# A change to a kernel

A Trainium2 kernel in raw Bass for eight cores. Each change is traced through the code before it is run; then its result is given, and at the end why.

## The inputs

From the reference program:

~~~python
kernel_name = 'mk_recurrent_d2_jaxref_1024_1cded3'
~~~

The reference program's inputs, by name, type and shape, before any split over the cores:

~~~text
L0_attn_x: float32 [8, 2048, 1024]
L0_attn_Wq: float32 [16, 64, 1024]
L0_attn_bq: float32 [16, 64]
L0_attn_Wk: float32 [16, 64, 1024]
L0_attn_bk: float32 [16, 64]
L0_attn_Wv: float32 [16, 64, 1024]
L0_attn_bv: float32 [16, 64]
L0_ffn_w_gate: float32 [2816, 1024]
L0_ffn_w_up: float32 [2816, 1024]
L0_ffn_w_down: float32 [1024, 2816]
L1_attn_norm_w: float32 [1024]
L1_attn_A_w: float32 [1024, 1024]
L1_attn_A_b: float32 [1024]
L1_attn_B_w: float32 [1024, 1024]
L1_attn_C_w: float32 [1024, 1024]
L1_attn_D_w: float32 [1024, 1024]
L1_attn_out_w: float32 [1024, 1024]
L1_attn_out_b: float32 [1024]
L1_ffn_norm_weight: float32 [1024]
L1_ffn_gate_w: float32 [8, 1024]
L1_ffn_w1: float32 [8, 2048, 1024]
L1_ffn_b1: float32 [8, 2048]
L1_ffn_w2: float32 [8, 1024, 2048]
L1_ffn_b2: float32 [8, 1024]
~~~

## The kernel

This version passes the check below. Parts that the changes do not touch are left out, as marked.

~~~python
import numpy as np
import ml_dtypes
import concourse.bass as bass
import concourse.mybir as mybir
from concourse.bass_types import AP
from concourse.bass_utils import run_bass_kernel_spmd
F32 = mybir.dt.float32
BF16 = mybir.dt.bfloat16
I32 = mybir.dt.int32
U16 = mybir.dt.uint16
AF = mybir.ActivationFunctionType
ALU = mybir.AluOpType
AX = mybir.AxisListType
B, S, D = 8, 2048, 1024
NT = S // 128
ND = D // 128
H, HD = 16, 64
NP = H // 2
FFN_I = 2816
MOE_H = 2048
NE = 8
class _NullInst:
    def then_inc(self, *a, **k):
        return self
class _NullEng:
    def __getattr__(self, name):
        def f(*a, **k):
            return _NullInst()
        return f
class Ctr:
    def __init__(self, handle):
        self.h = handle
        self.v = 0
    def bump(self, n=1):
        self.v += n
        return self.v
# ... lines 37 to 39 left out
        self.which = which
# ... lines 41 to 53 left out
        def _(e):
            narrative(Prog("sync", e, sems))
        @block.gpsimd
        def _(e):
            narrative(Prog("gpsimd", e, sems))
        @block.tensor
        def _(e):
            narrative(Prog("tensor", e, sems))
        @block.vector
        def _(e):
            narrative(Prog("vector", e, sems))
        @block.scalar
        def _(e):
            narrative(Prog("scalar", e, sems))
def alloc_sems(nc, names):
    return {n: nc.semaphore(n).__enter__() for n in names}
SEM_NAMES = ["sx0", "sx1", "sw0", "sw1", "sw2", "sw3", "gw0", "gw1", "gw2",
             "gw3", "gpd", "sac", "sb2", "ted", "ved", "sed", "std0", "std1",
             "stx0", "stx1", "pod", "scs", "zfs", "tal"]
SEM_GROUPS = {"rings": 8, "wfs": 3, "xts": 8, "xrs": 3, "b2s": 2, "oss": 2, "gas": 4,
              "fin": 4, "xld": 4, "xtr": 4, "rowl": 3, "qbo": 3, "wqk": 2,
              "wvl": 1, "cst": 2, "sot": 2, "wdt": 1, "sld": 1, "xml": 1, "x1o": 1,
              "nwl": 1, "zst": 1, "tst": 1, "zld": 4, "wfl": 4, "owl": 2, "x2l": 4}
SEM_NAMES += [f"{g}{i}" for g, n in SEM_GROUPS.items() for i in range(n)]
class _NSWrap:
    def __init__(self, nc, pfx):
        self._nc = nc
        self._pfx = pfx
    def alloc_sbuf_tensor(self, name, shape, dtype, **kw):
        return self._nc.alloc_sbuf_tensor(self._pfx + name, shape, dtype, **kw)
    def alloc_sbuf_tensor_at(self, name, shape, dtype, **kw):
        return self._nc.alloc_sbuf_tensor_at(self._pfx + name, shape, dtype, **kw)
    def __getattr__(self, a):
        return getattr(self._nc, a)
def phase_barrier(p):
    ctrs = [getattr(p, n) for n in SEM_NAMES]
    for eng in (p.te, p.ve, p.se, p.gp, p.sy):
        for c in ctrs:
            if c.v > 0:
                eng.wait_ge(c.h, c.v)
def strided_ap(t, offset, dims):
    base = t[:].ap[0]
    return AP(t[:].tensor, t[:].offset + offset, [list(base)] + [list(d) for d in dims])
def done_by(inst, ctr, n=1):
    inst.then_inc(ctr.h, n)
    return (ctr, ctr.bump(n))
def after(eng, *tokens):
    for t in tokens:
        if t is not None:
            eng.wait_ge(t[0].h, t[1])
def make_shared(nc, base):
    at = [(base + 31) // 32 * 32]
    sh = {}
    for name, rows, cols, dtype, size in (
            ("ident", 128, 128, BF16, 2), ("identf", 128, 128, F32, 4),
            ("maskd", 128, 128, BF16, 2), ("ones", 128, 128, BF16, 2),
# ... lines 110 to 113 left out
            ("mv1", 128, 2 * NT, F32, 4), ("rstd1", 128, NT, F32, 4),
            ("c01", 128, NT, F32, 4), ("rq", 128, NT, F32, 4), ("nn", 128, 8, F32, 4),
            ("cf", 128, 8, F32, 4), ("b1s", 128, 128, F32, 4), ("abs", 128, 8, F32, 4),
            ("nwa", 128, 8, F32, 4), ("nw2a", 128, 8, F32, 4),
            ("gwf", 128, ND * NE, F32, 4), ("gws", 128, ND * NE, BF16, 2),
            ("rcs", 128, 2 * NE, F32, 4), ("zcol", 128, 1, F32, 4),
            ("wt1", 128, NT, F32, 4), ("wt2", 128, NT, F32, 4), ("ps1", 128, NT, I32, 4),
            ("ps2", 128, NT, I32, 4), ("cnt", 128, 1, F32, 4), ("flag", 128, 1, I32, 4)):
        sh[name] = nc.alloc_sbuf_tensor_at("s_" + name, [rows, cols], dtype, offset=at[0])
        at[0] += (cols * size + 31) // 32 * 32
    return sh, at[0]
def make_l0(nc, dram, pq, sh, wa, pfx="a_"):
    x_h = dram["x"]
    s_h = dram["s0"]
    x1_h = dram["x1"]
    gu_h = dram["wgu"]
    wd_h = dram["wd_flat"]
    wp_h = dram["wd_pre"]
    wp_ = wp_h.ap()
    wd2 = AP(wp_.tensor, wp_.offset, [[FFN_I, D], [1, FFN_I]])
    KB = 1024
    def place(name, shape, dtype, off):
        return nc.alloc_sbuf_tensor_at(pfx + name, shape, dtype, offset=off)
    ident, identf, maskd, ones = sh["ident"], sh["identf"], sh["maskd"], sh["ones"]
    bqs, bks, rs, bst = sh["bqs"], sh["bks"], sh["rs"], sh["bst"]
    mv, rstd, c0, kon = sh["mv"], sh["rstd"], sh["c0"], sh["kon"]
    bm, rc = sh["bm"], sh["rc"]
    mv1, rstd1, c01, rq, nn, cf = (sh["mv1"], sh["rstd1"], sh["c01"], sh["rq"], sh["nn"],
                                   sh["cf"])
    xa = wa + 88 * KB
    ta = xa + 44 * KB
# ... lines 145 to 170 left out
    xm = place("xm", [128, D], F32, ma + 8 * KB)
    xr = place("xr", [128, D], F32, ma + 12 * KB)
    nw2b = place("nw2b", [128, D], F32, ma + 16 * KB)
    zb = place("zb", [128, D], BF16, ma + 20 * KB)
    tb = place("tb", [128, D], BF16, ma + 22 * KB)
    assert ma + 24 * KB <= ua + 64, (ma + 24 * KB, ua)
    SL = [(s * 512, min(512, FFN_I - s * 512)) for s in range(6)]
    UNITS = [("d", u, 0, 0) for u in range(22)]
# ... lines 179 to 182 left out
    NU = len(UNITS)
    def blocks(ap):
        return ap.rearrange("p (n w) -> p n w", w=16)
    def spread(ap):
        return AP(ap.tensor, ap.offset, [list(ap.ap[0]), list(ap.ap[1]), [0, 16]])
    def pair(t, off, stride, n, w):
        b = t[:]
        return AP(b.tensor, b.offset + off, [list(b.ap[0]), [stride, n], [1, w]])
    def narrative(p, layer1):
        V, A, T, G, Y = p.ve, p.se, p.te, p.gp, p.sy
        given = {}
        nxt = layer1(p, given)
        k_xl, k_xn, k_xT, k_xfree = {}, {}, {}, {}
        def load_x(i):
            after(Y, k_xn.get(i - 4))
            k_xl[i] = done_by(Y.dma_start(out=xt[i % 4][:],
                                          in_=x_h.ap()[i * 128:(i + 1) * 128, :]),
                              p.xld[i % 4], 16)
# ... lines 201 to 205 left out
        def load_wqk(hp, free=None):
            after(G, free)
            k_wqk[hp] = done_by(G.dma_start(
                out=wqk[hp % 2][:], in_=dram["wqk_t"].ap()[hp]), p.wqk[hp % 2], 16)
        def load_wv(g, free=None):
            after(G, free)
            k_wv[g] = done_by(G.dma_start(out=wv[:], in_=dram["wv_t"].ap()[g]),
                              p.wvl0, 16)
# ... lines 214 to 220 left out
        G.memset(kon[:, 2:4], -0.5)
        k_kon = done_by(G.memset(kon[:, 4:5], -1.0), p.pod)
        V.memset(ones[:], 1.0)
        for i in range(2):
# ... lines 225 to 227 left out
        def stats(i):
# ... lines 229 to 236 left out
            k = done_by(G.tensor_tensor(r_, mv[:, 2 * i + 1:2 * i + 2], kon[:, 0:1],
                                        ALU.add), p.pod)
            after(G, k)
            k = done_by(G.tensor_tensor(r_, r_, kon[:, 2:3], ALU.pow), p.pod)
            after(G, k)
            k = done_by(G.tensor_tensor(c_, mv[:, 2 * i:2 * i + 1], r_, ALU.mult), p.pod)
            after(G, k)
            k = done_by(G.tensor_tensor(c_, c_, kon[:, 4:5], ALU.mult), p.pod)
            after(A, k, k_xT.get(i - 4))
            k_xn[i] = done_by(A.activation(xnb[i % 4][:], xt[i % 4][:], AF.Identity,
                                           bias=c_, scale=r_), p.sed)
            after(Y, k_xn[i])
            k_xT[i] = done_by(Y.dma_start_transpose(
                out=xnT[:].rearrange("p (j s) -> p j s", j=ND)[:, :, i * 128:(i + 1) * 128],
                in_=xnb[i % 4][:]), p.xtr[i % 4], 16)
# ... lines 252 to 254 left out
        def load_row(u):
            if u >= NU:
                return
            kind, s, gu, r = UNITS[u]
            if kind == "d":
                src = wd_h.ap()[s * 128:(s + 1) * 128, :]
            elif kind == "x":
                src = x_h.ap()[0:128, :]
            else:
                r0 = gu * FFN_I + s * 512 + r * 128
                src = gu_h.ap()[r0:r0 + 128, :]
            after(Y, k_rfree.get(u - 3))
            k_rl[u] = done_by(Y.dma_start(out=row[u % 3][:], in_=src), p.rowl[u % 3], 16)
        def quant(t, q, nb, k_in, k_qb):
# ... lines 269 to 272 left out
            V.drain()
            yield 1.3
            V.tensor_scalar(b_, b_, 2.0 ** 66 / 6.0, 1e-12 * 2.0 ** 66, ALU.mult, ALU.max)
            V.drain()
            V.reciprocal(r_, b_)
            V.drain()
            yield 0.9
            V.scalar_tensor_tensor(blocks(t), blocks(t), 2.0 ** -60, spread(r_),
                                   ALU.mult, ALU.mult)
            V.drain()
            yield 1.35
            q16 = q.bitcast(U16)
            hi = t.bitcast(U16).rearrange("p (n two) -> p n two", two=2)[:, :, 1]
# ... lines 286 to 289 left out
            V.drain()
            yield 1.2
            k_done = done_by(V.scalar_tensor_tensor(
                blocks(q), blocks(q), 2.0 ** 60, spread(b_), ALU.mult, ALU.mult), p.ved)
            V.drain()
            yield 1.35
            return k_read, k_done
        k_wd = []
# ... lines 298 to 338 left out
        def misc():
            n = nm[0]
            nm[0] += 1
            return 6 + n % 2
# ... lines 343 to 388 left out
        def quarter0(n):
            yield from proj_qk(0, n, 0)
            yield from proj_qk(0, n, 1)
            for i in range(4 * n, 4 * n + 4):
                yield from proj_v(0, i)
# ... lines 394 to 413 left out
        STEPS = [(hp, qt, kc) for hp in range(NP) for qt in range(4)
                 for kc in range(4 * qt + 4)]
        NS = len(STEPS)
        def shape(n):
            hp, qt, kc = STEPS[n]
            c = max(0, kc - 4 * qt) * 128
            return c, 512 - c
# ... lines 421 to 439 left out
        def expo(n):
            c, w = shape(n)
            after(A, k_S[n])
            k_ex[n] = done_by(A.activation(
                pair(ex[n % 3], c, 512, 2, w), pair(pq[2 * (n % 2)], c, 512, 2, w),
                AF.Exp), p.sed)
# ... lines 446 to 458 left out
        def sums_out(u, n):
            after(A, k_av[n], k_tr.get(u - 1))
            A.activation(sT[:, 0:512], pq[4][0:65, :], AF.Identity)
            k_sT[u] = done_by(A.activation(sT[:, 512:1024], pq[5][0:65, :], AF.Identity),
                              p.sed)
# ... lines 464 to 490 left out
        FW = [96 + 64 + 33] + [97] * 5 + [64, 0]
        wt = [0.35 + shape(n)[1] / 512 for n in range(NS)]
        WST = sum(wt[0:40])
# ... lines 494 to 507 left out
        def work(cost):
            spent[1] += cost
            while wleft[0] and spent[0] < spent[1]:
                c = next(wgen, None)
                if c is None:
                    wleft[0] = False
                else:
                    spent[0] += c
# ... lines 516 to 521 left out
        def filler(cost, until=None):
            fcost[1] += cost
            while fleft[0] and (fcost[0] < fcost[1] or (until and not until())):
                c = next(fill, None)
                if c is None:
                    fleft[0] = False
                else:
                    fcost[0] += c
        pend = []
        def step(n, look):
# ... lines 532 to 564 left out
            if pend and pend[0][1] <= n:
                while busy[0] and next(fill, None):
                    pass
                tail(pend.pop(0)[0])
# ... lines 569 to 585 left out
        def load_xr(t):
            if t >= NT:
                return
            r_ = row[(X1 + t) % 3]
            after(Y, k_rfree.get(X1 + t - 3))
            k_xr[t] = done_by(Y.dma_start(out=r_[:], in_=x_h.ap()[t * 128:(t + 1) * 128, :]),
                              p.rowl[(X1 + t) % 3], 16)
        def norm_x(t):
            if t >= NT:
                return
            r_ = row[(X1 + t) % 3]
            after(A, k_xr[t])
            k_xin[t] = done_by(A.activation(r_[:], r_[:], AF.Identity,
                                            bias=c0[:, t:t + 1], scale=rstd[:, t:t + 1]),
                               p.sed)
        k_gu, k_h, k_hT, k_dn, k_g, k_mx, k_x1, k_sl, k_xm = ({} for _ in range(9))
        def quant_x(t):
            n = nq[0]
            nq[0] += 1
            k_rfree[X1 + t], k = yield from quant(row[(X1 + t) % 3][:], qb[n % 3][:], 64,
                                                  k_xin[t], k_qfree.get(n - 3))
            after(Y, k, k_gu.get((t - 2, 5)))
            k_xq[t] = k_qfree[n] = done_by(Y.dma_start_transpose(
                out=xqT[t % 2][:].rearrange("p (j c) -> p j c", j=ND), in_=qb[n % 3][:]),
                p.qbo[n % 3], 16)
            load_xr(t + 3)
        PC = [(0, 1024), (1024, 1024), (2048, 768)]
        def quant_h(t, i):
            n = nq[0]
            nq[0] += 1
            o, w = PC[i]
            k_hq[t, i], k = yield from quant(hh[:, o:o + w], qb[n % 3][:, 0:w], w // 16,
                                             None, k_qfree.get(n - 3))
            after(Y, k, k_dn.get(t - 2))
            k_hT[t, i] = k_qfree[n] = done_by(Y.dma_start_transpose(
                out=hqT[t % 2][:, o:o + w].rearrange("p (j c) -> p j c", c=128),
                in_=qb[n % 3][:, 0:w]), p.qbo[n % 3], 16)
        k_hq = {}
        def gate_up(t, s):
            h0, hw = SL[s]
            b = 2 * ((6 * t + s) % 3)
            prev = (t, s - 3) if s >= 3 else (t - 1, s + 3)
            after(T, k_h.get(prev), k_xq[t])
            if t == 0:
                after(T, *k_ws[s])
                after(T, k_sT[31], k_so[31])
            for gu in range(2):
                o = s * 8192 + gu * ND * hw
                for j in range(ND):
                    inst = T.matmul(pq[b + gu][:, 0:hw], xqT[t % 2][:, j * 128:(j + 1) * 128],
                                    wgu[:, o + j * hw:o + (j + 1) * hw],
                                    start=(j == 0), stop=(j == ND - 1))
            k_gu[t, s] = done_by(inst, p.ted)
            h_ = hh[:, h0:h0 + hw]
            after(A, k_gu[t, s], k_hq.get((t - 1, s // 2)))
            k = done_by(A.activation(h_, pq[b][:, 0:hw], AF.Silu), p.sed)
            after(V, k)
            k_h[t, s] = done_by(V.tensor_tensor(h_, h_, pq[b + 1][:, 0:hw], ALU.mult), p.ved)
            V.drain()
        def down(t, half):
            b = 6 + half
            after(T, k_g.get((t - 1, half)), *(k_hT[t, i] for i in range(3)))
            if t == 0:
                after(T, k_wdT[-1], k_so[31])
            for j in range(22):
                inst = T.matmul(pq[b][:], hqT[t % 2][:, j * 128:(j + 1) * 128],
                                wdT[:, j * D + half * 512:j * D + (half + 1) * 512],
                                start=(j == 0), stop=(j == 21))
            k_dn[t] = done_by(inst, p.ted)
            after(A, k_dn[t], k_x1.get(t - 1), k_xr1.get(t - 1))
            k_g[t, half] = done_by(A.activation(gg[:, half * 512:(half + 1) * 512],
                                                pq[b][:], AF.Silu), p.sed)
        def load_sx(t):
            after(Y, k_mx.get(t - 1))
            if t == 0:
                after(Y, k_st[30], k_st[31], k_gu[0, 0])
                done_by(Y.dma_start(
                    out=nw2b[:], in_=dram["normw2_row"].ap().partition_broadcast(128)),
                    p.nwl0, 16)
            k_sl[t] = done_by(Y.dma_start(out=st[:],
                                          in_=s_h.ap()[t * 128:(t + 1) * 128, :]),
                              p.sld0, 16)
            k_xm[t] = done_by(Y.dma_start(out=xm[:],
                                          in_=x_h.ap()[t * 128:(t + 1) * 128, :]),
                              p.xml0, 16)
        k_cf, k_zs, k_xf, k_ts, k_xr1 = {}, {}, {}, {}, {}
        def mix(t):
            after(V, k_g[t, 0], k_g[t, 1], k_sl[t], k_xm[t])
            V.tensor_tensor(gg[:], gg[:], st[:], ALU.mult)
            V.drain()
            k_mx[t] = done_by(V.tensor_tensor(gg[:], gg[:], xm[:], ALU.add), p.ved)
            V.drain()
            after(Y, k_mx[t])
            k_x1[t] = given["x1", t] = done_by(Y.dma_start(
                out=x1_h.ap()[t * 128:(t + 1) * 128, :], in_=gg[:]), p.x1o0, 16)
            V.bn_stats(bst[:, 0:6], gg[:, 0:512])
            V.bn_stats(bst[:, 6:12], gg[:, 512:1024])
            V.drain()
            k = done_by(V.bn_aggr(mv1[:, 2 * t:2 * t + 2], bst[:, 0:12]), p.ved)
            V.drain()
            mean, var = mv1[:, 2 * t:2 * t + 1], mv1[:, 2 * t + 1:2 * t + 2]
            r_, c_, q_ = rstd1[:, t:t + 1], c01[:, t:t + 1], rq[:, t:t + 1]
            one2 = [list(nn[:].ap[0]), [0, 2]]
            after(G, k, k_kon, k_xr1.get(t - 1))
            k = done_by(G.tensor_tensor(r_, var, kon[:, 0:1], ALU.add), p.pod)
            after(G, k)
            k = done_by(G.tensor_tensor(r_, r_, kon[:, 2:3], ALU.pow), p.pod)
            after(G, k)
            G.tensor_tensor(c_, mean, r_, ALU.mult)
            k = done_by(G.tensor_tensor(nn[:, 4:5], var, r_, ALU.mult), p.pod)
            after(G, k)
            G.tensor_tensor(c_, c_, kon[:, 4:5], ALU.mult)
            k = done_by(G.tensor_tensor(nn[:, 4:5], nn[:, 4:5], r_, ALU.mult), p.pod)
            after(G, k)
            rr = AP(nn[:].tensor, nn[:].offset + 4, one2)
            k = done_by(G.tensor_tensor(nn[:, 0:2], rr, kon[:, 0:2], ALU.add), p.pod)
            after(G, k)
            k = done_by(G.tensor_tensor(nn[:, 2:4], nn[:, 0:2], kon[:, 2:4], ALU.pow), p.pod)
            after(G, k)
            G.tensor_tensor(cf[:, 0:2],
                            AP(r_.tensor, r_.offset, [list(r_.ap[0]), [0, 2]]), nn[:, 2:4], ALU.mult)
            k_cf[t] = done_by(G.tensor_tensor(cf[:, 2:4],
                                              AP(c_.tensor, c_.offset, [list(c_.ap[0]), [0, 2]]),
                                              nn[:, 2:4], ALU.mult), p.pod)
            k = done_by(G.tensor_tensor(q_, nn[:, 0:1], nn[:, 2:3], ALU.mult), p.pod)
            after(G, k)
            given["rq"] = done_by(G.tensor_tensor(q_, q_, nn[:, 3:4], ALU.mult), p.pod)
        def rows(t):
            after(A, k_cf[t], k_zs.get(t - 1))
            k = done_by(A.activation(zb[:], gg[:], AF.Identity, bias=cf[:, 2:3],
                                     scale=cf[:, 0:1]), p.sed)
            after(Y, k)
            k_zs[t] = given["z", t] = done_by(Y.dma_start(
                out=dram["z"].ap()[t * 128:(t + 1) * 128, :], in_=zb[:]), p.zst0, 16)
            after(A, k_xf.get(t - 1))
            k_xr1[t] = done_by(A.activation(xr[:], gg[:], AF.Identity, bias=cf[:, 3:4],
                                            scale=cf[:, 1:2]), p.sed)
            given["rows", t] = k_xr1[t]
        def token_rows(t):
            after(V, k_xr1[t], k_ts.get(t - 1))
            if t == 0:
                after(V, (p.nwl0, 16))
            k_xf[t] = done_by(V.tensor_tensor(tb[:], xr[:], nw2b[:], ALU.mult), p.ved)
            after(Y, k_xf[t])
            k_ts[t] = given["t", t] = done_by(Y.dma_start(
                out=dram["t"].ap()[t * 128:(t + 1) * 128, :], in_=tb[:]), p.tst0, 16)
        def run(gen):
            for _ in gen:
                pass
        def part(gen, cost):
            while cost > 0:
                c = next(gen, None)
                if c is None:
                    return
                cost -= c
        for t in range(1, 4):
            load_xr(t)
        norm_x(1)
        next(nxt)
        for t in range(NT):
            end = t == NT - 1
            gate_up(t, 0)
            if t >= 1:
                run(quant_h(t - 1, 2))
            if t >= 2:
                rows(t - 2)
            gate_up(t, 1)
            given["gu", 1] = k_gu[t, 1]
            if t >= 2:
                token_rows(t - 2)
            if end:
                next(nxt)
            if t + 1 < NT:
                run(quant_x(t + 1))
                norm_x(t + 2)
            gate_up(t, 2)
            given["gu", 2] = k_gu[t, 2]
            if end:
                next(nxt)
            run(quant_h(t, 0))
            gate_up(t, 3)
            given["gu", 3], given["h", 3] = k_gu[t, 3], k_h[t, 3]
            g1 = quant_h(t, 1)
            part(g1, 3.0)
            if t >= 1:
                down(t - 1, 0)
            gate_up(t, 4)
            given["h", 4] = k_h[t, 4]
            run(g1)
            if end:
                next(nxt)
            if t >= 1:
                down(t - 1, 1)
            gate_up(t, 5)
            if t >= 1:
                mix(t - 1)
            load_sx(t)
            if 1 <= t < (SLOTS // 128 + 3) // 4:
                next(nxt)
        run(quant_h(NT - 1, 2))
        rows(NT - 2)
        next(nxt)
        token_rows(NT - 2)
        down(NT - 1, 0)
        down(NT - 1, 1)
        given["dn"] = k_dn[NT - 1]
        given["g"] = k_g[NT - 1, 1]
        mix(NT - 1)
        rows(NT - 1)
        token_rows(NT - 1)
        for _ in nxt:
            pass
    return narrative
def _emit_layernorm(p, xn_out, xtile, stt, eps=1e-5, out2=None):
    p.ve.bn_stats(stt[:, 0:6], xtile[:, 0:512])
    p.ve.bn_stats(stt[:, 6:12], xtile[:, 512:1024])
    p.ve.drain()
# ... lines 803 to 824 left out
def make_l1_attn(nc, dram, pq, pfx="c_"):
# ... lines 826 to 835 left out
    xt = [nc.alloc_sbuf_tensor(f"xt{i}", [128, D], F32) for i in range(2)]
    xn1t = [nc.alloc_sbuf_tensor(f"xn1t{i}", [128, D], F32) for i in range(2)]
    xn2b = [nc.alloc_sbuf_tensor(f"xn2b{i}", [128, D], BF16) for i in range(2)]
    tmp = nc.alloc_sbuf_tensor("tmp", [128, D], F32)
    xn2T = nc.alloc_sbuf_tensor("xn2T", [128, ND * S], BF16)
    hT = nc.alloc_sbuf_tensor("hT", [128, ND * S], BF16)
    wsl = [nc.alloc_sbuf_tensor(f"wsl{i}", [128, 4 * ND * 128], BF16) for i in range(2)]
    owT = nc.alloc_sbuf_tensor("owT", [128, ND * D], BF16)
    ab_sb = nc.alloc_sbuf_tensor("ab_sb", [128, 8], F32)
    nwb = nc.alloc_sbuf_tensor("nwb", [128, D], F32)
    obb = nc.alloc_sbuf_tensor("obb", [128, D], F32)
    nwr = nc.alloc_sbuf_tensor("nwr", [1, D], BF16)
    obr = nc.alloc_sbuf_tensor("obr", [1, D], BF16)
    onesb = nc.alloc_sbuf_tensor("onesb", [1, 128], BF16)
    ident = nc.alloc_sbuf_tensor("ident_s", [128, 128], BF16)
    stats = nc.alloc_sbuf_tensor("stats", [128, 32], F32)
    ga = nc.alloc_sbuf_tensor("ga", [128, S], F32)
    gb_ = nc.alloc_sbuf_tensor("gb_", [128, S], F32)
    gc = nc.alloc_sbuf_tensor("gc", [128, S], F32)
    gd = nc.alloc_sbuf_tensor("gd", [128, S], F32)
    hs_ = nc.alloc_sbuf_tensor("hs_", [128, S], F32)
    zcol = nc.alloc_sbuf_tensor("zcol", [128, 1], F32)
    s1t = [nc.alloc_sbuf_tensor(f"s1t{i}", [128, D], F32) for i in range(2)]
    def narrative(p):
# ... lines 860 to 967 left out
        for nk in range(ND):
# ... lines 969 to 981 left out
            for w in range(4):
                for ch in range(4):
                    bank = pq[(w * 4 + ch) % 2]
                    if not (nk == 0 and w == 0 and ch < 2):
                        p.te.wait_ge(p.sed.h, se_ev[(w * 4 + ch - 2) % 100]
                                     if False else se_gprev2)
                    for j in range(ND):
# ... lines 989 to 1076 left out
def make_l1_ffn(nc, dram, pq, pfx="d_"):
# ... lines 1078 to 1090 left out
    xt = [nc.alloc_sbuf_tensor(f"xt{i}", [128, D], F32) for i in range(2)]
    tmp = nc.alloc_sbuf_tensor("tmp", [128, D], F32)
    tb = [nc.alloc_sbuf_tensor(f"tb{i}", [128, D], BF16) for i in range(2)]
    tT = nc.alloc_sbuf_tensor("tT", [128, ND * S], BF16)
    acc = nc.alloc_sbuf_tensor("acc", [128, NT * D], F32)
    hTh = nc.alloc_sbuf_tensor("hTh", [128, NHC2 * 512], BF16)
    w1e = nc.alloc_sbuf_tensor("w1e", [128, ND * MOE_H], BF16)
    w2e = nc.alloc_sbuf_tensor("w2e", [128, NHC2 * D], BF16)
    gwTs = nc.alloc_sbuf_tensor("gwTs", [128, ND * NE], BF16)
    b1s = nc.alloc_sbuf_tensor("b1s", [128, 128], F32)
    b2r = nc.alloc_sbuf_tensor("b2r", [1, D], BF16)
    b2b = nc.alloc_sbuf_tensor("b2b", [128, D], F32)
    nwb = nc.alloc_sbuf_tensor("nwb", [128, D], F32)
    nwr = nc.alloc_sbuf_tensor("nwr", [1, D], BF16)
    onesb = nc.alloc_sbuf_tensor("onesb", [1, 128], BF16)
    ident = nc.alloc_sbuf_tensor("ident_s", [128, 128], BF16)
    stats = nc.alloc_sbuf_tensor("stats", [128, 32], F32)
    gl = nc.alloc_sbuf_tensor("gl", [128, NT * NE], F32)
    comb = nc.alloc_sbuf_tensor("comb", [128, NT * NE], F32)
    gsc = nc.alloc_sbuf_tensor("gsc", [128, 16], F32)
# ... lines 1111 to 1408 left out
        p.sy.wait_ge(p.gw2.h, p.gw2.v)
        p.sy.wait_ge(p.gw3.h, p.gw3.v)
        p.sy.wait_ge(p.std0.h, p.std0.v)
        p.sy.wait_ge(p.std1.h, p.std1.v)
    return narrative
CAP = 640
NBLK = CAP // 128
SLOTS = NE * CAP
HALF = CAP // 2
K0 = 3
def make_l1(nc, dram, pq, sh, wa, pfx="e_"):
    x_h = dram["x1"]
    z_h = dram["z"]
    t_h = dram["t"]
    w_h = dram["wabcd_t"]
    o_h = dram["out"]
    xs_h = dram["xs"]
    os_h = dram["os"]
    w1_h = dram["w1T"]
    w2_h = dram["w2T"]
    b2_h = dram["b2_row"]
    KB = 1024
    def place(name, shape, dtype, off):
        return nc.alloc_sbuf_tensor_at(pfx + name, shape, dtype, offset=off)
    tri, ones, b1s, abs_ = sh["tri"], sh["ones"], sh["b1s"], sh["abs"]
    nwa, nw2a, gwf, gws = sh["nwa"], sh["nw2a"], sh["gwf"], sh["gws"]
    rcs, zcol, rstd, c0, rq = sh["rcs"], sh["zcol"], sh["rstd1"], sh["c01"], sh["rq"]
    wt1, wt2, ps1, ps2 = sh["wt1"], sh["wt2"], sh["ps1"], sh["ps2"]
    cnt, flag = sh["cnt"], sh["flag"]
    W8 = NT * NE
    zT = place("zT", [128, ND * S], BF16, wa)
    wf = [place(f"wf{i}", [128, D], F32, wa + (32 + 4 * i) * KB) for i in range(4)]
    wb = [place(f"wb{i}", [128, 4 * D], BF16, wa + (48 + 8 * i) * KB) for i in range(2)]
    gt = {}
    for k, n in enumerate("abcd"):
        gt[n] = [place(f"g{n}{i}", [128, 512], F32, wa + (64 + 4 * k + 2 * i) * KB)
                 for i in range(2)]
    hT = place("hT", [128, ND * S], BF16, wa + 80 * KB)
    ring = [place(f"ring{i}", [128, 4096], BF16, wa + (112 + 8 * i) * KB) for i in range(8)]
    tall = place("tall", [128, NT * D], BF16, wa + 144 * KB)
# ... lines 1449 to 1463 left out
    def temp(name, cols, dtype, nbytes):
        t = place(name, [128, cols], dtype, tmp[0])
        tmp[0] += nbytes
        return t
# ... lines 1468 to 1476 left out
    def b3(t, n, w):
        b = t[:]
        return AP(b.tensor, b.offset, [list(b.ap[0]), [1, n], [0, w]])
    def r3(t):
        return t[:].rearrange("p (t e) -> p t e", e=NE)
    def rc3(k):
        b = rcs[:]
        return AP(b.tensor, b.offset + k * NE, [list(b.ap[0]), [0, NT], [1, NE]])
    def two_banks(b):
        x = pq[b]
        return AP(x.tensor, x.offset, [list(x.ap[0]), [512, 2], [1, HALF]])
    def narrative(p, l0):
        V, A, T, G, Y = p.ve, p.se, p.te, p.gp, p.sy
        k_tri = done_by(G.dma_start(out=tri[:], in_=dram["tri"].ap()), p.gpd, 16)
        for t, h in ((b1s, "b1_act"), (abs_, "ab_act"), (nwa, "nw_act"),
                     (nw2a, "nw2_act"), (gwf, "gw_act"), (rcs, "rt_const")):
            k_con = done_by(Y.dma_start(out=t[:], in_=dram[h].ap()), p.sac, 16)
        k_zero = done_by(G.memset(zero[:], 0.0), p.pod)
        V.memset(zcol[:], 0.0)
        yield
        after(V, k_con)
        k_gw = done_by(V.tensor_tensor(
            gws[:].rearrange("p (j e) -> p j e", e=NE),
            gwf[:].rearrange("p (j e) -> p j e", e=NE), b3(nw2a, ND, NE), ALU.mult), p.ved)
        after(A, k_zero)
        xs_rows = xs_h.ap().rearrange("(p r) d -> p r d", p=128)
        zr = zero[:]
        for r in range(0, SLOTS // 128, 4):
            n = min(4, SLOTS // 128 - r)
            k_fill = done_by(A.dma_start(
                out=xs_rows[:, r:r + n, :],
                in_=AP(zr.tensor, zr.offset, [list(zr.ap[0]), [0, n], [1, D]])), p.zfs, 16)
            yield
        k_zT = {}
        for g in range(3):
            after(Y, l0["z", 4 * g + 3], l0["gu", 1])
            k_zT[g] = done_by(Y.dma_start_transpose(
                out=zT[:].rearrange("p (j s) -> p j s", j=ND)[:, :, g * 512:(g + 1) * 512],
                in_=z_h.ap()[g * 512:(g + 1) * 512, :]), p.zld[g], 16)
        yield
        k_wf, k_wm = {}, {}
        k_w, ab_free = {}, {}
        def load_w(nk, free=None):
            for w in range(4):
                after(Y, k_wm.get((nk - 1, w)), free)
                k_wf[nk, w] = done_by(Y.dma_start(out=wf[w][:], in_=w_h.ap()[nk, w]),
                                      p.wfl[w], 16)
        def scale_w(nk, w):
            after(V, k_wf[nk, w])
            if w == 0:
                after(V, ab_free.get(nk - 2))
            k_w[nk] = k_wm[nk, w] = done_by(V.tensor_tensor(
                wb[nk % 2][:, w * D:(w + 1) * D].rearrange("p (j n) -> p j n", j=ND),
                wf[w][:].rearrange("p (j n) -> p j n", j=ND), b3(nwa, ND, 128),
                ALU.mult), p.ved)
        load_w(0, l0["gu", 2])
        yield
        after(V, l0["gu", 3])
        for w in range(4):
            scale_w(0, w)
        yield
        k_bank = {b: l0["h", 3 + b // 2] for b in range(4)}
        k_g = {n: {} for n in "abcd"}
        n_ch = [0]
        k_hT = {}
        carry = {}
        def chunk(nk, ch):
            w_ = wb[nk % 2]
            r = n_ch[0] % 2
            n_ch[0] += 1
            for n, w in (("d", 3), ("b", 1), ("a", 0), ("c", 2)):
                b = "dbac".index(n)
                bank = pq[b]
                after(T, k_bank.get(b), k_w[nk])
                if nk == 0:
                    after(T, k_zT[ch])
                for j in range(ND):
                    inst = T.matmul(bank[:], w_[:, w * D + j * 128:w * D + (j + 1) * 128],
                                    zT[:, j * S + ch * 512:j * S + (ch + 1) * 512],
                                    start=(j == 0), stop=(j == ND - 1))
                k_mm = done_by(inst, p.ted)
                g_ = gt[n][r]
                if n == "b":
                    after(V, k_mm, k_g["d"][r])
                    k_bank[b] = k_g["b"][r] = done_by(V.tensor_tensor(
                        g_[:], bank[:], gt["d"][r][:], ALU.mult), p.ved)
                    V.drain()
                    continue
                if n == "d":
                    after(A, k_mm, k_g["b"].get(r))
                    inst = A.activation(g_[:], bank[:], AF.Sigmoid)
                elif n == "a":
                    after(A, k_mm, k_hT.get(r))
                    inst = A.activation(g_[:], bank[:], AF.Sigmoid, bias=abs_[:, nk:nk + 1])
                else:
                    after(A, k_mm, k_hT.get(r))
                    inst = A.activation(g_[:], bank[:], AF.Sigmoid)
                k_bank[b] = k_g[n][r] = done_by(inst, p.sed)
                if n == "a":
                    after(V, k_g["a"][r])
                    init = zcol[:] if ch == 0 else carry[0]
                    V.tensor_tensor_scan(gt["b"][r][:], gt["a"][r][:], gt["b"][r][:],
                                         init, ALU.mult, ALU.add)
                    carry[0] = gt["b"][r][:, 511:512]
                    V.drain()
                elif n == "c":
                    after(V, k_g["c"][r])
                    k_hT[r] = done_by(V.tensor_tensor(
                        hT[:, nk * S + ch * 512:nk * S + (ch + 1) * 512],
                        gt["c"][r][:], gt["b"][r][:], ALU.mult), p.ved)
            ab_free[nk] = k_mm
        chunk(0, 0)
        load_w(1)
        yield
        for i in range(12, NT):
            after(Y, l0["z", i])
            k_zT[3] = done_by(Y.dma_start_transpose(
                out=zT[:].rearrange("p (j s) -> p j s", j=ND)[:, :, i * 128:(i + 1) * 128],
                in_=z_h.ap()[i * 128:(i + 1) * 128, :]), p.zld3, 16)
        after(Y, l0["t", NT - 1], l0["x1", NT - 1])
        k_tall = done_by(Y.dma_start(
            out=tall[:].rearrange("p (t d) -> p t d", d=D),
            in_=t_h.ap().rearrange("(t p) d -> p t d", p=128)), p.tal, 16)
        piece_tok, piece_free = {}, {}
        piece_next = [0]
        def load_piece():
            k = piece_next[0]
            if k >= 8 * NE:
                return
            piece_next[0] += 1
            e, i = k // 8, k % 8
            if k >= 8:
                after(G, piece_free[k - 8])
            if i < 4:
                d_ = ring[i][:].rearrange("p (j h) -> p j h", j=ND)
                s_ = w1_h.ap()[e].rearrange("(j p) h -> p j h", p=128) \
                    [:, :, i * 512:(i + 1) * 512]
            else:
                q = i - 4
                d_ = ring[i][:].rearrange("p (j d) -> p j d", j=4)
                s_ = w2_h.ap()[e].rearrange("(j p) d -> p j d", p=128) \
                    [:, 4 * q:4 * q + 4, :]
            piece_tok[k] = done_by(G.dma_start(out=d_, in_=s_), p.rings[k % 8], 16)
        after(G, l0["dn"])
        for i in range(4):
            load_piece()
        for ch in range(1, 4):
            chunk(0, ch)
            scale_w(1, ch - 1)
        scale_w(1, 3)
        lgp = pq[6]
        after(T, l0["g"], k_gw)
        for tc in range(NT):
            for j in range(ND):
                inst = T.matmul(lgp[:, tc * NE:(tc + 1) * NE],
                                zT[:, j * S + tc * 128:j * S + (tc + 1) * 128],
                                gws[:, j * NE:(j + 1) * NE],
                                start=(j == 0), stop=(j == ND - 1))
        k_lg = done_by(inst, p.ted)
        def top(src, one, best):
            V.tensor_reduce(best[:], r3(src), axis=AX.X, op=ALU.max)
            V.drain()
            V.tensor_tensor(r3(rk), r3(src), b3(best, NT, NE), ALU.is_equal)
            V.drain()
            V.tensor_tensor(r3(rk), r3(rk), rc3(0), ALU.mult)
            V.drain()
            V.tensor_reduce(mx[:], r3(rk), axis=AX.X, op=ALU.max)
            V.drain()
            V.tensor_tensor(r3(one), rc3(0), b3(mx, NT, NE), ALU.is_equal)
            V.drain()
        load_w(2)
        chunk(1, 0)
        after(V, k_lg, l0["rq"])
        V.tensor_tensor(r3(lg), lgp[:, 0:W8].rearrange("p (t e) -> p t e", e=NE),
                        b3(rq, NT, NE), ALU.mult)
        V.drain()
        top(lg, oh1, m1)
        V.scalar_tensor_tensor(ta[:], oh1[:], -1e30, lg[:], ALU.mult, ALU.add)
        V.drain()
        top(ta, oh2, m2)
        k_m = done_by(V.tensor_tensor(msk[:], oh1[:], oh2[:], ALU.add), p.ved)
        k_d = done_by(V.tensor_tensor(m1[:], m1[:], m2[:], ALU.subtract), p.ved)
# ... lines 1659 to 1693 left out
        for tc in range(NT):
            for ps in (ps1, ps2):
                k_sc = done_by(G.indirect_dma_start(
                    out=xs_h.ap(), out_offset=bass.IndirectOffsetOnAxis(ps[:, tc:tc + 1], 0),
                    in_=tall[:, tc * D:(tc + 1) * D], in_offset=None,
                    bounds_check=last_slot, oob_is_err=False), p.scs, 16)
        for w in range(2):
            scale_w(2, w)
        for ch in range(2, 4):
            chunk(1, ch)
            scale_w(2, ch)
        for nk in range(2, K0):
            load_w(nk + 1)
            for ch in range(4):
                chunk(nk, ch)
                scale_w(nk + 1, ch)
        k_first = k_hT[(n_ch[0] - 1) % 2]
        k_wfree = k_wm[K0, 3]
        k_xT, k_mm1 = {}, {}
        def load_xT(e):
            if e < NE:
                after(Y, k_mm1.get(e - 2), k_sc if e == 0 else None,
                      k_first if e < 2 else None)
                k_xT[e] = done_by(Y.dma_start_transpose(
                    out=xTe[e % 2][:].rearrange("p (j c) -> p j c", j=ND),
                    in_=xs_h.ap()[e * CAP:(e + 1) * CAP, :]), p.xrs[e % 2], 16)
        k_b2, b2_free = {}, {}
        def load_b2(e):
            after(Y, b2_free.get(e - 2), k_first if e < 2 else None)
            k_b2[e] = done_by(Y.dma_start(
                out=b2b[e % 2][:],
                in_=b2_h.ap()[:, e * D:(e + 1) * D].partition_broadcast(128)),
                p.b2s[e % 2], 16)
        load_b2(0)
        load_xT(0)
        after(G, k_sc)
        for i in range(4):
            load_piece()
        k_h, k_mm2, k_o = {}, {}, {}
        ost_n = [0]
        for e in range(NE):
            if e + 1 < NE:
                load_b2(e + 1)
            load_xT(e + 1)
            after(T, k_xT[e])
            for hc in range(16):
                b = (hc % 2) * 2
# ... lines 1741 to 1790 left out
            for q in range(4):
                piece_free[e * 8 + 4 + q] = k_mm
            for q in range(4):
                load_piece()
        k_moe = k_mm
        k_oall = [k_o[ost_n[0] - 2], k_o[ost_n[0] - 1]]
        k_gy, gb_free, k_xg = {}, {}, {}
        def gather_pair(tc):
            r = tc % 2
            after(Y, k_moe if tc == 0 else None)
            k_xg[tc] = done_by(Y.dma_start(
                out=gy[:, tc * D:(tc + 1) * D], in_=x_h.ap()[tc * 128:(tc + 1) * 128, :]),
                p.xts[tc % 8], 16)
            after(G, *(k_oall if tc == 0 else ()))
            after(G, gb_free.get(tc - 2))
            ks = []
            for n, (ps, buf) in enumerate(((ps1, gb0), (ps2, gb1))):
                ks.append(done_by(G.indirect_dma_start(
                    out=buf[r][:], out_offset=None, in_=os_h.ap(),
                    in_offset=bass.IndirectOffsetOnAxis(ps[:, tc:tc + 1], 0),
                    bounds_check=last_slot, oob_is_err=False), p.gas[2 * r + n], 16))
            return ks
        def gate_tile(tc, ks):
            r = tc % 2
            g_ = gy[:, tc * D:(tc + 1) * D]
            after(A, k_xg[tc])
            k = done_by(A.activation(g_, g_, AF.Identity, bias=c0[:, tc:tc + 1],
                                     scale=rstd[:, tc:tc + 1]), p.sed)
            after(V, k, *ks)
            V.scalar_tensor_tensor(g_, gb0[r][:], wt1[:, tc:tc + 1], g_,
                                   ALU.mult, ALU.add)
            V.drain()
            k_gy[tc] = gb_free[tc] = done_by(V.scalar_tensor_tensor(
                g_, gb1[r][:], wt2[:, tc:tc + 1], g_, ALU.mult, ALU.add), p.ved)
        k_pair = {}
        load_w(K0 + 1, k_oall[0])
        after(Y, k_oall[1])
        for tc in range(2):
            k_pair[tc] = gather_pair(tc)
        seen = [0]
        def gate_step():
            seen[0] += 1
            tc = seen[0] - 3
            if 0 <= tc < NT:
                gate_tile(tc, k_pair[tc])
                if tc + 2 < NT:
                    k_pair[tc + 2] = gather_pair(tc + 2)
        k_ow = {}
        def load_ow(i, free):
            after(G, *free)
            k_ow[i] = done_by(G.dma_start(
                out=ow[i][:].rearrange("p (j n) -> p j n", j=4),
                in_=dram["outwT"].ap()[i * 512:(i + 1) * 512, :]
                .rearrange("(j p) n -> p j n", p=128)), p.owl[i], 16)
        for nk in range(K0, ND):
            if K0 < nk < ND - 1:
                load_w(nk + 1)
            for ch in range(4):
                chunk(nk, ch)
                if nk + 1 < ND:
                    scale_w(nk + 1, ch)
                gate_step()
            if nk == ND - 2:
# ... lines 1854 to 1859 left out
        def load_x(tc):
            if tc < NT:
                after(Y, k_ab if tc % 4 >= 2 else None, k_moe, b2_free[NE - 1],
                      k_x2f.get(tc - 4))
                k_x2[tc] = done_by(Y.dma_start(
                    out=xt2[tc % 4][:], in_=x_h.ap()[tc * 128:(tc + 1) * 128, :]),
                    p.x2l[tc % 4], 16)
# ... lines 1867 to 1870 left out
        for tc in range(NT):
# ... lines 1872 to 1882 left out
            g_ = gy[:, tc * D:(tc + 1) * D]
            after(A, k_gy[tc])
            k_s = done_by(A.activation(g_, g_, AF.Silu), p.sed)
            for half in range(2):
# ... lines 1887 to 1910 left out
_EXT_INPUTS = [
# ... lines 1912 to 1922 left out
_INTERNALS = [("s0", [S, D]), ("x1", [S, D]), ("xn1", [S, D]), ("s1", [S, D]),
              ("os", [SLOTS, D])]
_INTERNALS_BF = [("wd_pre", [FFN_I, D]), ("xs", [SLOTS, D]), ("z", [S, D]), ("t", [S, D])]
def build_fused():
    nc = bass.Bass("TRN2", target_bir_lowering=False)
    dram = {}
    for n, sh in _EXT_INPUTS:
        dram[n] = nc.dram_tensor(n, sh, F32, kind="ExternalInput")
    for n, sh in _INTERNALS:
        dram[n] = nc.dram_tensor(n, sh, F32, kind="Internal")
    for n, sh in _INTERNALS_BF:
        dram[n] = nc.dram_tensor(n, sh, BF16, kind="Internal")
    dram["out"] = nc.dram_tensor("out", [S, D], F32, kind="ExternalOutput")
    psum = nc.alloc_psum_tensor("psum", [128, 4096], F32)
    pq = [psum[:, 512 * i:512 * (i + 1)] for i in range(8)]
    sems = alloc_sems(nc, SEM_NAMES)
    base = nc.sbuf_base
    sh, wa = make_shared(nc, base)
    narrA = make_l0(nc, dram, pq, sh, wa)
    narrE = make_l1(nc, dram, pq, sh, wa)
    nc.sbuf_base = base
    narrC = make_l1_attn(nc, dram, pq)
    nc.sbuf_base = base
    narrD = make_l1_ffn(nc, dram, pq)
    def narrative(p):
        narrA(p, narrE)
        with p.eng.If(p.eng.value_load(sh["flag"][0:1, 0:1])):
            phase_barrier(p)
            narrC(p)
            phase_barrier(p)
            narrD(p)
# ... lines 1954 to 2026 left out
def kernel(**inputs):
    shared, x = _prep_inputs(inputs)
    nc = build_fused()
    maps = [dict(shared, x=np.ascontiguousarray(x[b])) for b in range(B)]
    res = run_bass_kernel_spmd(nc, maps, core_ids=list(range(B)))
    return np.stack([r["out"] for r in res.results])
~~~

## The check

Each version is built for the chip and then run in the instruction-level simulator with its race detector on. The run must end, and the outputs must be finite and agree with the reference within bounds. A version can fail by a data race, a semaphore race, a deadlock, NaN or inf, wrong values, a read of memory that it has not written, or a refusal by the build. The simulator fills memory that was never written with NaN and refuses most reads of bytes that still belong to an earlier tile.

## Change 1, to the kernel above

~~~diff
--- before.py
+++ after.py
@@ -121,7 +121,9 @@
             ("ps2", 128, NT, I32, 4), ("cnt", 128, 1, F32, 4), ("flag", 128, 1, I32, 4)):
         sh[name] = nc.alloc_sbuf_tensor_at("s_" + name, [rows, cols], dtype, offset=at[0])
         at[0] += (cols * size + 31) // 32 * 32
-    return sh, at[0]
+    wa = at[0]
+    sh["zT"] = nc.alloc_sbuf_tensor_at("s_zT", [128, ND * S], BF16, offset=wa)
+    return sh, wa
 def make_l0(nc, dram, pq, sh, wa, pfx="a_"):
     x_h = dram["x"]
     s_h = dram["s0"]
@@ -715,17 +717,24 @@
             k = done_by(A.activation(zb[:], gg[:], AF.Identity, bias=cf[:, 2:3],
                                      scale=cf[:, 0:1]), p.sed)
             after(Y, k)
-            k_zs[t] = given["z", t] = done_by(Y.dma_start(
-                out=dram["z"].ap()[t * 128:(t + 1) * 128, :], in_=zb[:]), p.zst0, 16)
+            if t < NT - 3:
+                k_zs[t] = done_by(Y.dma_start(
+                    out=dram["z"].ap()[t * 128:(t + 1) * 128, :], in_=zb[:]), p.zst0, 16)
+            else:
+                after(Y, k_gu[NT - 1, 1])
+                k_zs[t] = done_by(Y.dma_start_transpose(
+                    out=sh["zT"][:].rearrange("p (j s) -> p j s", j=ND)
+                    [:, :, t * 128:(t + 1) * 128], in_=zb[:]), p.zst0, 16)
+            given["z", t] = k_zs[t]
             after(A, k_xf.get(t - 1))
             k_xr1[t] = done_by(A.activation(xr[:], gg[:], AF.Identity, bias=cf[:, 3:4],
                                             scale=cf[:, 1:2]), p.sed)
             given["rows", t] = k_xr1[t]
         def token_rows(t):
-            after(V, k_xr1[t], k_ts.get(t - 1))
+            after(G, k_xr1[t], k_ts.get(t - 1))
             if t == 0:
-                after(V, (p.nwl0, 16))
-            k_xf[t] = done_by(V.tensor_tensor(tb[:], xr[:], nw2b[:], ALU.mult), p.ved)
+                after(G, (p.nwl0, 16))
+            k_xf[t] = done_by(G.tensor_tensor(tb[:], xr[:], nw2b[:], ALU.mult), p.pod)
             after(Y, k_xf[t])
             k_ts[t] = given["t", t] = done_by(Y.dma_start(
                 out=dram["t"].ap()[t * 128:(t + 1) * 128, :], in_=tb[:]), p.tst0, 16)
@@ -745,16 +754,14 @@
         for t in range(NT):
             end = t == NT - 1
             gate_up(t, 0)
+            if t >= 2:
+                mix(t - 2)
             if t >= 1:
-                run(quant_h(t - 1, 2))
-            if t >= 2:
-                rows(t - 2)
+                load_sx(t - 1)
             gate_up(t, 1)
             given["gu", 1] = k_gu[t, 1]
             if t >= 2:
-                token_rows(t - 2)
-            if end:
-                next(nxt)
+                rows(t - 2)
             if t + 1 < NT:
                 run(quant_x(t + 1))
                 norm_x(t + 2)
@@ -762,7 +769,11 @@
             given["gu", 2] = k_gu[t, 2]
             if end:
                 next(nxt)
+            if t >= 2:
+                token_rows(t - 2)
             run(quant_h(t, 0))
+            if end:
+                next(nxt)
             gate_up(t, 3)
             given["gu", 3], given["h", 3] = k_gu[t, 3], k_h[t, 3]
             g1 = quant_h(t, 1)
@@ -777,19 +788,18 @@
             if t >= 1:
                 down(t - 1, 1)
             gate_up(t, 5)
-            if t >= 1:
-                mix(t - 1)
-            load_sx(t)
+            run(quant_h(t, 2))
             if 1 <= t < (SLOTS // 128 + 3) // 4:
                 next(nxt)
-        run(quant_h(NT - 1, 2))
+        mix(NT - 2)
+        load_sx(NT - 1)
+        next(nxt)
         rows(NT - 2)
-        next(nxt)
-        token_rows(NT - 2)
         down(NT - 1, 0)
         down(NT - 1, 1)
         given["dn"] = k_dn[NT - 1]
         given["g"] = k_g[NT - 1, 1]
+        token_rows(NT - 2)
         mix(NT - 1)
         rows(NT - 1)
         token_rows(NT - 1)
@@ -1415,7 +1425,7 @@
 NBLK = CAP // 128
 SLOTS = NE * CAP
 HALF = CAP // 2
-K0 = 3
+K0 = 4
 def make_l1(nc, dram, pq, sh, wa, pfx="e_"):
     x_h = dram["x1"]
     z_h = dram["z"]
@@ -1436,7 +1446,7 @@
     wt1, wt2, ps1, ps2 = sh["wt1"], sh["wt2"], sh["ps1"], sh["ps2"]
     cnt, flag = sh["cnt"], sh["flag"]
     W8 = NT * NE
-    zT = place("zT", [128, ND * S], BF16, wa)
+    zT = sh["zT"]
     wf = [place(f"wf{i}", [128, D], F32, wa + (32 + 4 * i) * KB) for i in range(4)]
     wb = [place(f"wb{i}", [128, 4 * D], BF16, wa + (48 + 8 * i) * KB) for i in range(2)]
     gt = {}
@@ -1507,13 +1517,6 @@
                 out=xs_rows[:, r:r + n, :],
                 in_=AP(zr.tensor, zr.offset, [list(zr.ap[0]), [0, n], [1, D]])), p.zfs, 16)
             yield
-        k_zT = {}
-        for g in range(3):
-            after(Y, l0["z", 4 * g + 3], l0["gu", 1])
-            k_zT[g] = done_by(Y.dma_start_transpose(
-                out=zT[:].rearrange("p (j s) -> p j s", j=ND)[:, :, g * 512:(g + 1) * 512],
-                in_=z_h.ap()[g * 512:(g + 1) * 512, :]), p.zld[g], 16)
-        yield
         k_wf, k_wm = {}, {}
         k_w, ab_free = {}, {}
         def load_w(nk, free=None):
@@ -1529,8 +1532,17 @@
                 wb[nk % 2][:, w * D:(w + 1) * D].rearrange("p (j n) -> p j n", j=ND),
                 wf[w][:].rearrange("p (j n) -> p j n", j=ND), b3(nwa, ND, 128),
                 ALU.mult), p.ved)
+        k_zT = {}
+        def load_z(g):
+            after(Y, l0["z", 4 * g + 3], l0["gu", 1])
+            k_zT[g] = done_by(Y.dma_start_transpose(
+                out=zT[:].rearrange("p (j s) -> p j s", j=ND)[:, :, g * 512:(g + 1) * 512],
+                in_=z_h.ap()[g * 512:(g + 1) * 512, :]), p.zld[g], 16)
         load_w(0, l0["gu", 2])
         yield
+        load_z(0)
+        yield
+        load_z(1)
         after(V, l0["gu", 3])
         for w in range(4):
             scale_w(0, w)
@@ -1549,7 +1561,7 @@
                 bank = pq[b]
                 after(T, k_bank.get(b), k_w[nk])
                 if nk == 0:
-                    after(T, k_zT[ch])
+                    after(T, k_zT[ch], k_z12 if ch == 3 else None)
                 for j in range(ND):
                     inst = T.matmul(bank[:], w_[:, w * D + j * 128:w * D + (j + 1) * 128],
                                     zT[:, j * S + ch * 512:j * S + (ch + 1) * 512],
@@ -1585,14 +1597,15 @@
                         hT[:, nk * S + ch * 512:nk * S + (ch + 1) * 512],
                         gt["c"][r][:], gt["b"][r][:], ALU.mult), p.ved)
             ab_free[nk] = k_mm
+        load_z(2)
+        after(Y, l0["z", 12])
+        k_z12 = done_by(Y.dma_start_transpose(
+            out=zT[:].rearrange("p (j s) -> p j s", j=ND)[:, :, 1536:1664],
+            in_=z_h.ap()[1536:1664, :]), p.zld3, 16)
         chunk(0, 0)
         load_w(1)
         yield
-        for i in range(12, NT):
-            after(Y, l0["z", i])
-            k_zT[3] = done_by(Y.dma_start_transpose(
-                out=zT[:].rearrange("p (j s) -> p j s", j=ND)[:, :, i * 128:(i + 1) * 128],
-                in_=z_h.ap()[i * 128:(i + 1) * 128, :]), p.zld3, 16)
+        k_zT[3] = l0["z", NT - 1]
         after(Y, l0["t", NT - 1], l0["x1", NT - 1])
         k_tall = done_by(Y.dma_start(
             out=tall[:].rearrange("p (t d) -> p t d", d=D),
@@ -1617,7 +1630,7 @@
                 s_ = w2_h.ap()[e].rearrange("(j p) d -> p j d", p=128) \
                     [:, 4 * q:4 * q + 4, :]
             piece_tok[k] = done_by(G.dma_start(out=d_, in_=s_), p.rings[k % 8], 16)
-        after(G, l0["dn"])
+        after(G, l0["dn"], k_zT[3])
         for i in range(4):
             load_piece()
         for ch in range(1, 4):
@@ -1646,7 +1659,7 @@
             V.drain()
         load_w(2)
         chunk(1, 0)
-        after(V, k_lg, l0["rq"])
+        after(V, k_lg, l0["rq"], l0["t", NT - 1])
         V.tensor_tensor(r3(lg), lgp[:, 0:W8].rearrange("p (t e) -> p t e", e=NE),
                         b3(rq, NT, NE), ALU.mult)
         V.drain()
@@ -1726,7 +1739,7 @@
                 p.b2s[e % 2], 16)
         load_b2(0)
         load_xT(0)
-        after(G, k_sc)
+        after(G, k_sc, k_xT[0])
         for i in range(4):
             load_piece()
         k_h, k_mm2, k_o = {}, {}, {}
~~~

### Trace

1. The hunks, in order.
 - `make_shared`: adds `sh["zT"]` at `wa`, 32 KiB per partition, and returns `wa` unchanged.
 - `rows`: tiles t < 13 still go to DRAM z. Tiles 13 to 15 are transposed from `zb` straight into zT, still on `zst0`.
 - `token_rows`: moves from V to G, `ved` to `pod`.
 - Main loop: `mix(t-2)`, `load_sx(t-1)`, `rows`, `token_rows`, `quant_h(t,2)` and the `next(nxt)` calls move.
 - Tail: reordered.
 - `K0`: 3 to 4.
 - `make_l1`: zT is the shared tensor; the three group transposes become `load_z`, spread over later pieces; tile 12 has its own token `k_z12`; `k_zT[3] = l0["z", NT - 1]`.
 - Added waits: G on `k_zT[3]`, V on `l0["t", NT - 1]`, G on `k_xT[0]`.

2. zT's bytes. `wgu` is indexed with `o = s * 8192`, so a bf16 slice takes 16 KiB, and zT (0 to 32 KiB) would cover slices 0 and 1 if `wgu` starts at `wa`. That placement is left out, but the old waits on `gu` 1, 2 and 3 for zT, wf and wb agree with it. Could a direct transpose overwrite live weights? `rows(13)` runs at t=15 after `gate_up(15,1)`, and its `after(Y, k_gu[NT - 1, 1])` names a token that then exists. TensorE matmuls complete in order, so that token also covers slice 0. `rows(14)` and `rows(15)` come later with the same wait. Closed.

3. `zst0` and `zb`. Each A write of `zb` waits `k_zs.get(t - 1)`, so one DMA is in flight on that semaphore. `k_zT[3]` is the sixteenth, value 256, and implies that tiles 13 and 14 landed. Tile 12 goes through DRAM and `zld3`; `chunk(0,3)` waits `k_z12`. Groups 0 to 2 have `zld0` to `zld2`. All of zT is written before `chunk(0,3)` ends, and the `lgp` matmuls follow it on T. Every new transpose is issued from Y, one stream, as the Trainium skill's DMA page requires of transposes in flight together.

4. Generator count. The calls before the loop reach the first yield and emit fill one; t=1 to 9 emit the other nine fills. At t=15 the calls after `gate_up(15,2)`, `quant_h(15,0)` and `g1` give `load_w(0)`, `load_z(0)`, and `load_z(1)` with `scale_w(0,*)`. The call after `load_sx(15)` gives `load_z(2)`, `k_z12`, `chunk(0,0)` and `load_w(1)`. Keys needed: `gu` 2 is set before the first, z 3 and 7 long before, `gu` 3 before the third. The call after `load_sx(15)` needs z 11, z 12, h 3 and h 4, and the final loop z 15, all present. `k_z12` is assigned before `chunk(0,3)`. No missing key here.

5. `mix` and `load_sx`. At t=1 `load_sx(0)` loads `st`, `xm` and `nw2b`. At t=2 `mix(0)` finds `k_g[0,*]` from iteration 1 and `k_sl[0]`, then `load_sx(1)` waits `k_mx[0]`. At t=15 `mix(13)` and `load_sx(14)`; after the loop `mix(14)`, `load_sx(15)`, `mix(15)`. `down(t-1,0)` overwrites `gg` after `k_x1[t-2]` and `k_xr1[t-2]`, both emitted earlier in iteration t. For `down(15)`, `mix(14)` and `rows(14)` precede it. The bn reads of `gg` come before `k_cf`, hence before `k_xr1`.

6. `quant_h(t,2)` at the end of t. It reads `hh` columns 2048 to 2815, from slices 4 and 5, written just before on V with drains. The cyclic order on `nq` is still x, h0, h1, h2. `k_hq[t,2]` exists before `gate_up(t+1,4)`; `down(15)` finds all three `k_hT[15,i]`. The wait `k_dn.get(t - 2)` names a token from iteration t-1.

7. `token_rows` on G. `xr`, `nw2b` and `tb` are SBUF, elementwise mult is legal there, and the result only rounds to bf16. `xr` is rewritten by A after `k_xf`, now a `pod` token; `tb` after `k_ts`. G is FIFO, so `pod` values keep meaning. `rows(15)` needs `k_xf[14]`: `token_rows(14)` comes before `mix(15)`. Is a V order lost? V used to finish the `nw2b` reads before its routing temporaries; the new `l0["t", NT - 1]` wait on V covers G's read and the DMA.

8. Removed Y waits on z 13 to 15. Formerly they stood before `k_tall`. Now Y reaches `k_tall` (wa+144 to 176 KiB) after t 15 and x1 15, with no wait that names the transpose of tile 15, which reads `zb`. Does `tall` cover `zb`? `zb` is at `ma + 20 KB` and `ma` is left out, so this stays open. The wait that V gained in step 7 suggests that part of the ma region lies under the routing temporaries, which does not settle `tall`.

9. New waits and cycles. G waits `k_zT[3]`, which needs A's `rows(15)`, which needs `k_cf[15]`, earlier on G. G waits `k_xT[0]`, which needs `k_sc` and `k_first`; the printed chunks need no later G work. V's wait on t 15 needs G's `token_rows(15)`, which comes before the piece loads. No cycle.

10. `K0 = 4`, weights. Loop nk = 2, 3 loads 3 and 4; `k_wfree = k_wm[4, 3]` exists. After the experts `load_w(5)`, then nk=5 and 6 load 6 and 7. All present. But the weights kept over the experts are now nk=4 in `wb[0]`, where nk=3 sat in `wb[1]`. Does an expert buffer lie over `wb[0]`? Those placements are left out, and a token such as `k_first`, which precedes `scale_w(4,3)`, would not guard it. Open.

11. `K0 = 4`, gate steps. `gate_step` handles `tc = seen[0] - 3`; tile 15 needs 18 calls. The loop with K0=3 made 5 × 4 = 20; now 4 × 4 = 16, ending at tile 13. `k_gy[14]` and `k_gy[15]` are read by `after(A, k_gy[tc])` in the output loop. Any flush must be in the left-out lines after `if nk == ND - 2:` or at the head of the output loop. The bound `tc < NT` tolerates extra calls there. If none exists, tracing stops on a missing key before any run. The printed lines do not decide it.

12. Weighing. The riskiest printed access, the direct transposes over weight slices 0 and 1, is closed by `after(Y, k_gu[NT - 1, 1])`, and the reader by `k_zT[3]` and `k_z12`. What stays open rests on unseen lines: first the last two gate tiles (a build stop), then `wb[0]` under the experts, then `tall` against `zb`. No printed line establishes a fault, and the moved waits are matched one for one, so a pass is the likelier forecast, with real doubt over `K0`.

Verdict before the run: it passes the check (chance of passing: 60 in 100).

### Result

The version failed with a semaphore race.

~~~text
SemaphoreRace: SP (I-1222) increments semaphore 140:xts5 from 16 to 32 and is not ordered after Activation (I-36573)'s wait for it >= 16, which can be met by SP (I-1206) (incremented it to 16) and also by this update: on hardware the wait may pass after either.
~~~

## Trying a fix

SP increments `xts5` for gate tile 5 (I-1206, to 16) and for tile 13 (I-1222, to 32), both in `gather_pair` through `p.xts[tc % 8]`. Activation waits for the 16 in `gate_tile(5)`. Nothing in `gather_pair` makes Y wait; only `load_w` did. With `K0 = 3`, `load_w(7)` precedes gather 13 and waits for `k_wm[6, 3]`, which V issues just before tile 9. With `K0 = 4` the same token comes just before tile 5, so it covers tiles 0 to 4 only, and nk = 7 loads nothing. The `K0` line set this off; gathers 14 and 15 lack the order too. Each reuse needs the use eight tiles earlier. `k_gy[tc - 8]` gives it, since V waits there for the activation that follows the wait on `k_xg`. One wait in `gather_pair` covers all reuses and keeps `K0 = 4`.

~~~diff
--- before.py
+++ after.py
@@ -1811,5 +1811,5 @@
         def gather_pair(tc):
             r = tc % 2
-            after(Y, k_moe if tc == 0 else None)
+            after(Y, k_moe if tc == 0 else None, k_gy.get(tc - 8))
             k_xg[tc] = done_by(Y.dma_start(
                 out=gy[:, tc * D:(tc + 1) * D], in_=x_h.ap()[tc * 128:(tc + 1) * 128, :]),
~~~

For tiles 8 to 15 Y now waits for the finished gate tile that used the same semaphore, so the second increment follows Activation's wait. That tile was traced at least six gate steps earlier and needs only loads already issued on Y, so no cycle appears. No buffer or count changes. The build reached the simulator, so tiles 14 and 15 have their keys. The doubt is a second fault over left-out placements, such as `wb[0]` under the experts. Chance of passing: 80 in 100.

The patched version passed the check.

The run confirms that the added wait removes the reported race and that no other fault stops the check; the patched version was not run on a chip. It cures the fault and keeps `K0 = 4`, giving up only Y's freedom to run ahead. "Nothing in `gather_pair` makes Y wait; only `load_w` did" is too wide: tile 0 waits for `k_moe`, and `after(Y, k_oall[1])` stands before the first gathers. Neither wait orders tile 13 after tile 5. "Needs only loads already issued on Y" is false: `gate_tile` also waits for G's gathers, through `*ks`. There is still no cycle, since those gathers were issued earlier and wait only for the expert outputs and for earlier gate tiles.

## Why change 1 failed

A semaphore slot may be used again only when something orders the new increment after the wait on the old one, or after the increments which that wait counted. Before the change an unrelated weight load gave Y this order by chance.

The chip would be exposed too (not run): the Trainium skill's DMA page says that two DMAs in flight on one semaphore can fill each other's count, so A could read stale `gy`.

The trace in hindsight. Step 11 is where it went wrong. It visited this loop for `K0 = 4` and counted `gate_step` calls rightly, 20 against 16, but asked only whether tiles 14 and 15 are reached. It never followed `gather_pair` to `p.xts[tc % 8]`, nor asked what holds Y before a slot's second use.

The printed lines show it, except that six lines after `if nk == ND - 2:` are left out; by the message they do not order Y behind A's wait.

Step 12's "the moved waits are matched one for one" is therefore false: this incidental order was lost. Its "No printed line establishes a fault" overlooks the reuse of `xts5`, which the printed lines show, and its list of what stays open misses it as well. The doubts left open in steps 8, 10 and 11 did not show as faults, since the patched version keeps those lines and passed.

To carry over. When a loop bound moves work relative to other loads on the issuing queue, take each rotating DMA semaphore there and find, for every reuse, what orders the new increment after the wait on the earlier one, or after the increments which that wait counted.
